# A change to a kernel

A Trainium2 kernel in Tile for eight cores. Each change is traced through the code before it is run; then its result is given, and at the end why.

## The inputs

From the reference program:

~~~python
kernel_name = 'mk_seq_postln_d1_jaxref_r8_444841'
~~~

The reference program's inputs, by name, type and shape, before any split over the cores:

~~~text
L0_attn_x: bfloat16 [4, 1024, 128]
L0_attn_log_A_diag: bfloat16 [128, 16]
L0_attn_B_w: bfloat16 [16, 128]
L0_attn_C_w: bfloat16 [128, 16]
L0_attn_D_vec: bfloat16 [128]
L0_ffn_ln1_w: bfloat16 [128]
L0_ffn_ln1_b: bfloat16 [128]
L0_ffn_ln2_w: bfloat16 [128]
L0_ffn_ln2_b: bfloat16 [128]
L0_ffn_conv_w: bfloat16 [128, 1, 3]
L0_ffn_attn_w: bfloat16 [128, 384]
L0_ffn_proj_w: bfloat16 [128, 128]
L0_ffn_router_w: bfloat16 [128, 4]
L0_ffn_expert_wv: bfloat16 [4, 128, 1024]
L0_ffn_expert_proj: bfloat16 [4, 512, 128]
~~~

## The kernel

This version passes the check below. Parts that the changes do not touch are left out, as marked.

~~~python
import numpy as np
import concourse.bass as bass
import concourse.tile as tile
from concourse import mybir
F32 = mybir.dt.float32
BF = mybir.dt.bfloat16
ALU = mybir.AluOpType
ACTF = mybir.ActivationFunctionType
AX = mybir.AxisListType
EPS = 1e-5
FULL = 31.9
SHIFT = (14.0 * float(np.sqrt(8.0)), -34.0 * float(np.sqrt(8.0)))
S8 = float(1.0 / np.sqrt(8.0))
def input_shard_spec():
    return {"L0_attn_x": (("core_a", "core_b"), None, None)}
def _tables():
    p = np.arange(128)
    ident = np.eye(128, dtype=np.float32)
    l = np.arange(8)
    j = p // 16
    negpow = np.where(l[None] >= j[:, None], -(l[None] - j[:, None]), -1e30).astype(np.float32)
    wscale = -(7 - j)[:, None].astype(np.float32)
# ... lines 23 to 28 left out
    def rope(t):
        fr = t[..., None] * inv
        return [np.cos(fr).reshape(128, -1), np.sin(fr).reshape(128, -1)]
    ck = rope(p[:, None] + 128 * np.arange(8)[None])
    u = np.arange(64)
    bd = (p[:, None] // 8 == np.arange(16)[None]) / 256.0
    dyn = []
    for par in (0, 1):
        msk = np.where(p[:, None] <= 2 * u[None] + par, 3e38, 0.0)
        dyn.append(np.concatenate([msk] + rope(256 * np.arange(4)[None] + 2 * p[:, None] + par) + ck
                                  + [bd, -1.42 - 0.3 * np.log(2.0 * p[:, None] + par + 1.0)], 1))
    return cst, np.stack(dyn).reshape(256, -1).astype(np.float32)
def body(tc, ins, outs, dbg=None):
    nc = tc.nc
    cst_np, dyn_np = _tables()
    V, A, G, T, S = nc.vector, nc.scalar, nc.gpsimd, nc.tensor, nc.sync
# ... lines 45 to 48 left out
    with (
        tc.tile_pool(name="cst", bufs=1) as cp,
        tc.tile_pool(name="work", bufs=2) as wp,
        tc.tile_pool(name="pt", bufs=6) as ppool,
        tc.tile_pool(name="big", bufs=2, space=bass.MemoryType.PSUM) as bigp,
        tc.tile_pool(name="acc", bufs=1, space=bass.MemoryType.PSUM) as accp,
        tc.tile_pool(name="mid", bufs=3, space=bass.MemoryType.PSUM) as midp,
    ):
        def sb(name, shape, dt=F32):
            return cp.tile(shape, dt, name=name)
        def big(name):
            return bigp.tile([128, 1024], F32, name=name, tag="big")
        def mid(name, dt=F32):
            return midp.tile([128, 512 if dt == F32 else 1024], dt, name=name, tag="mid")
        sched = tc.manual_schedule()
        sched.__enter__()
        dma = lambda q, dst, src: q.dma_start(out=dst, in_=src)
        xt = sb("xt", [128, 1024], BF)
        lA = sb("lA", [128, 16], BF)
        Cw = sb("Cw", [128, 16], BF)
        rows = sb("rows", [48, 128], BF)
        rows2 = sb("rows2", [3, 128], BF)
        cst = sb("cst", [128, cst_np.shape[1]])
        convw = sb("convw", [128, 3], BF)
        wqkv = sb("wqkv", [128, 384], BF)
        dyn = sb("dyn", [128, dyn_np.shape[1]])
        projw = sb("projw", [128, 128], BF)
        rtw = sb("rtw", [128, 4], BF)
# ... lines 77 to 79 left out
        dyn_d = nc.inline_tensor(dyn_np, name="dyn_t")
        fold16 = lambda t: t.flatten().rearrange("(g r) -> g r", g=16)
        dma(S, xt[:], x_in[0].rearrange("(c l) d -> c (l d)", l=8))
        dma(A, lA[:], ins["L0_attn_log_A_diag"][:, :])
# ... lines 84 to 105 left out
        def take(n):
            r = cst[:, o[0]:o[0] + n]
            o[0] += n
            return r
        negpow, wscale, d16, negl, d8 = take(8), take(1), take(16), take(8), take(8)
        ident_t = sb("ident", [128, 128])
# ... lines 112 to 122 left out
        V.memset(dec[:, :, 0:1], 0.0)
        hT = sb("hT", [128, 1026])
        V.memset(hT[:, 0:2], 0.0)
        Vst = sb("Vst", [128, 8, 16, 32], BF)
        V.memset(Vst[:, :, :, 16:32], 1.0)
        V.tensor_copy(out=identb[:], in_=ident)
        epsc = sb("epsc", [128, 2])
        G.memset(epsc[:, 0:1], -0.5)
        heat = accp.tile([128, 512], F32, name="heat", tag="O")
        def warmup(n, w=512, heat=heat):
            for _ in range(n):
                T.matmul(heat[:, 0:w], warm[:, 0:128], warm[:, 0:w], start=True, stop=True)
        warmup(5)
        rep = sb("rep", [128, 2, 8, 16], BF)
        V.tensor_copy(out=rep[:, 0], in_=lA[:].unsqueeze(1).to_broadcast([128, 8, 16]))
        G.tensor_copy(out=rep[:, 1], in_=Cw[:].unsqueeze(1).to_broadcast([128, 8, 16]))
        XT = sb("XT", [128, 8, 128], BF)
        ec_ps = mid("ec_ps", BF)
        xTv = [big("xT%d" % h)[:, 0:512].bitcast(BF) for h in range(2)]
        def xt_half(h):
            for l in range(4):
                T.transpose(xTv[h][:, l * 128:(l + 1) * 128], xt[:, (4 * h + l) * 128:(4 * h + l + 1) * 128], identb[:])
            V.tensor_copy(out=XT[:, 4 * h:4 * h + 4].rearrange("p a b -> p (a b)"), in_=xTv[h][:, 0:512])
        xt_half(0)
        warmup(1, 128)
        T.transpose(ec_ps[:, 0:128], rep[:, 0].rearrange("p a b -> p (a b)"), identb[:])
        xt_half(1)
        warmup(1, 256)
        pt_ps = mid("pt_ps", BF)
        T.transpose(pt_ps[:, 0:48], rows[:], identb[0:48, 0:48])
        ET = sb("ET", [128, 128])
# ... lines 154 to 156 left out
        W = sb("W", [128, 128, 16])
        def make_w(q):
            V.tensor_tensor(out=W[:, 32 * q:32 * q + 32], in0=Gf[:, 32 * q:32 * q + 32].unsqueeze(2).to_broadcast([128, 32, 16]),
                            in1=d16.unsqueeze(1).to_broadcast([128, 32, 16]), op=ALU.mult)
        V.tensor_copy(out=Zb[:, 112:128], in_=pt_ps[:, 0:16])
# ... lines 162 to 169 left out
        bt_ps = mid("bt_ps")
        warmup(1, 256)
        for j in range(8):
            T.matmul(bt_ps[:, 0:128], Zb[:, 112 - 16 * j:240 - 16 * j], XT[:, j], start=(j == 0), stop=(j == 7))
        warmup(1)
        def make_dec(q):
            A.copy(out=dec[:, 4 * q:4 * q + 4, 1:128], in_=A8[:, 4 * q:4 * q + 4].unsqueeze(2).to_broadcast([128, 4, 127]))
# ... lines 177 to 187 left out
        CT = sb("CT", [128, 128])
# ... lines 189 to 201 left out
        CA = sb("CA", [128, 16, 8, 8])
        def make_ca(h):
            G.tensor_tensor(out=CA[:, 8 * h:8 * h + 8].rearrange("p g l d -> p (g l) d"),
                            in0=a2[:, 8 * h:8 * h + 8].rearrange("p g l -> p (g l)").unsqueeze(2).to_broadcast([128, 64, 8]),
                            in1=d8.unsqueeze(1).to_broadcast([128, 64, 8]), op=ALU.mult)
        M = sb("M", [128, 8, 128])
        def make_m(l0):
            for l in range(l0, l0 + 4):
                A.activation(M[:, l], ET[:], ACTF.Exp, scale=negpow[:, l:l + 1])
            G.tensor_tensor(out=M[:, l0:l0 + 4], in0=M[:, l0:l0 + 4], in1=CT[:].unsqueeze(1).to_broadcast([128, 4, 128]), op=ALU.mult)
# ... lines 212 to 234 left out
        for i in range(2):
            XK = sb("XK%d" % i, [128, 3, 16, 32], BF)
# ... lines 237 to 250 left out
        GM = sb("GM", [128, 144], BF)
# ... lines 252 to 265 left out
        H = sb("H", [128, 16, 128])
# ... lines 267 to 269 left out
        U = []
        def ustep(q):
            U.append(mid("U%d" % q))
            for k in range(4):
                g = 4 * q + k
                T.matmul(U[q][:, k * 128:(k + 1) * 128], W[:, g * 8:(g + 1) * 8, :].rearrange("p a b -> p (a b)"), Bs, start=True, stop=True)
            V.tensor_tensor_scan(out=H[:, 4 * q:4 * q + 4].rearrange("p a b -> p (a b)"),
                                 data0=dec[:, 4 * q:4 * q + 4].rearrange("p a b -> p (a b)"),
                                 data1=U[q][:], initial=0.0, op0=ALU.mult, op1=ALU.add)
        def hca(q):
            for g in range(4 * q, 4 * q + 4):
                T.matmul(yb[g // 8][:, g % 8 * 64:g % 8 * 64 + 64], H[:, g], CA[:, g].rearrange("p l d -> p (l d)"), start=False, stop=False, skip_group_check=True)
        def skip(b):
            for l in range(8):
                for h in range(2):
                    T.matmul(yv[b][:, :, l, :], XT[:, l], dg[:, h, 64 * b:64 * b + 64], start=(l == 0 and h == 0), stop=False, skip_group_check=True)
        def inchunk(b):
            for l0 in (0, 4):
                T.matmul(yv[b][:, :, l0:l0 + 4, :], Bt, M4[:, 8 * b:8 * b + 8, l0:l0 + 4, :], start=False, stop=(l0 == 4), skip_group_check=True)
# ... lines 289 to 299 left out
        inchunk(1)
        warmup(15)
        st = sb("st", [128, 8, 2, 6])
        mv = sb("mv", [128, 8, 2])
        ysb = sb("ysb", [128, 16, 8, 8])
# ... lines 305 to 307 left out
        for l in range(8):
            V.bn_stats(out=st[:, l, 0], in_=yv[0][:, :, l, :])
        A.copy(out=ysb[:, 0:8].rearrange("p g l d -> p (g l d)"), in_=yb[0][:, 0:512])
        for l in range(8):
            V.bn_stats(out=st[:, l, 1], in_=yv[1][:, :, l, :])
        A.copy(out=ysb[:, 8:16].rearrange("p g l d -> p (g l d)"), in_=yb[1][:, 0:512])
        for l in range(8):
            V.bn_aggr(out=mv[:, l], in_=st[:, l])
        var = sb("var", [128, 2, 8])
        V.tensor_scalar(out=var[:, 0], in0=mv[:, :, 1], scalar1=1.0 + EPS, scalar2=EPS * EPS, op0=ALU.mult, op1=ALU.add)
        V.tensor_scalar(out=var[:, 1], in0=mv[:, :, 1], scalar1=EPS, scalar2=None, op0=ALU.add)
        r = sb("r", [128, 2, 8])
        A.activation(r[:], var[:], ACTF.Sqrt)
        V.reciprocal(out=r[:], in_=r[:])
        mr = sb("mr", [128, 2, 8])
        V.scalar_tensor_tensor(out=mr[:], in0=r[:], scalar=-1.0, in1=mv[:, :, 0].unsqueeze(1).to_broadcast([128, 2, 8]), op0=ALU.mult, op1=ALU.mult)
        h1 = sb("h1", [128, 8, 128])
        ysl = lambda l: ysb[:, :, l, :]
        hd8 = lambda ap: ap.rearrange("p (g d) -> p g d", d=8)
        for l in range(8):
            if l in (1, 4, 6):
# ... lines 329 to 333 left out
        for l in range(8):
            T.transpose(tp[l // 4][:, l % 4 * 128:l % 4 * 128 + 128], h1[:, l], ident)
        warmup(9)
        hTv = hT[:, 2:1026].rearrange("d (c l) -> d l c", l=8)
        def evac(a, h, eng):
            c = slice(32 * a, 32 * a + 32)
            dst, src = hTv[:, 4 * h:4 * h + 4, c], tp[h][:, 0:512].rearrange("d (l c) -> d l c", l=4)[:, :, c]
            if eng is V:
                V.tensor_scalar(out=dst, in0=src, scalar1=lw1, scalar2=lb1, op0=ALU.mult, op1=ALU.add)
            else:
                A.activation(dst, src, ACTF.Identity, scale=lw1, bias=lb1)
# ... lines 345 to 347 left out
        def residual(ls):
            for l in ls:
                G.tensor_scalar(out=hd8(x1[:, l]), in0=ysl(l), scalar1=r[:, 1, l:l + 1], scalar2=mr[:, 1, l:l + 1], op0=ALU.mult, op1=ALU.add)
        def residual_out():
            for a in range(4):
                S.dma_start(out=x1q[:, a, :], in_=x1p[32 * a:32 * a + 32, :, bass.ds(par, 1), :])
        free = [3]
        def need(k):
            while free[0] < k:
                yield
            free[0] -= k
        hd = lambda ap: ap.rearrange("p (h d) -> p h d", d=8)
        bc = lambda ap: ap.unsqueeze(1).to_broadcast([128, 16, 8])
        class Prep:
            def __init__(self, a):
                self.a, self.s0, self.s1 = a, a * 256, a * 256 + 256
                self.XK = XKs[a % 2]
                self.XK2 = self.XK[:, 0:2].rearrange("p b h r -> p (b h) r")
            def wt(self, name, shape, dt=F32):
                return wp.tile(shape, dt, name="%s_%d" % (name, self.a), tag=name)
            def conv_dve(self):
                s0, s1 = self.s0, self.s1
                V.tensor_scalar(out=hc[:, s0:s1], in0=hT[:, s0:s1], scalar1=convf[:, 0:1], scalar2=None, op0=ALU.mult)
                for t in (1, 2):
                    V.scalar_tensor_tensor(out=hc[:, s0:s1], in0=hT[:, s0 + t:s1 + t], scalar=convf[:, t:t + 1], in1=hc[:, s0:s1], op0=ALU.mult, op1=ALU.add)
            def taps_act(self):
                s0, s1 = self.s0, self.s1
                self.tp = [hc[:, s0:s1], self.wt("tap1", [128, 256])[:], self.wt("tap2", [128, 256])[:]]
                for t in range(3):
                    A.activation(self.tp[t], hT[:, s0 + t:s1 + t], ACTF.Copy, scale=convf[:, t:t + 1])
            def taps_pool(self):
                s0, s1 = self.s0, self.s1
                self.tp = [hc[:, s0:s1], self.wt("tap1", [128, 256])[:], self.wt("tap2", [128, 256])[:]]
                for t in range(3):
                    G.tensor_tensor(out=self.tp[t], in0=hT[:, s0 + t:s1 + t], in1=convf[:, t:t + 1].to_broadcast([128, 256]), op=ALU.mult)
            def taps_sum(self):
                G.tensor_add(out=self.tp[0], in0=self.tp[0], in1=self.tp[1])
                G.tensor_add(out=self.tp[0], in0=self.tp[0], in1=self.tp[2])
            def hi(self, copy):
                copy(out=hcb[:, 0, self.s0:self.s1], in_=hc[:, self.s0:self.s1])
            def lo(self, eng):
                eng.tensor_sub(out=hcb[:, 1, self.s0:self.s1], in0=hc[:, self.s0:self.s1], in1=hcb[:, 0, self.s0:self.s1])
            def own(self, copy):
                copy(out=hcq[:, self.a], in_=hcb[:, :, self.s0:self.s1].rearrange("d e (r p) -> d e r p", p=2)[:, :, :, bass.ds(par, 1)])
# ... lines 392 to 404 left out
            def rope_k(self, b):
                a, KQ = self.a, self.KQ
                V.tensor_tensor(out=self.t1[:, b], in0=hd(KQ[b][:, 0:128]), in1=bc(ck4[:, 2 * a + b]), op=ALU.mult)
                V.tensor_tensor(out=self.t2[:, b], in0=hd(KQ[b][:, 128:256]), in1=bc(sk4[:, 2 * a + b]), op=ALU.mult)
            def rope_q(self, b):
                V.tensor_tensor(out=self.u[b][:], in0=hd(self.KQ[b][:, 384:512]), in1=bc((cq4, sq4)[b][:, self.a]), op=ALU.mult)
            def rope(self, b):
                self.rope_k(b)
                self.rope_q(b)
            def v_hi(self):
                for b in (1, 0):
                    A.copy(out=Vst[:, 2 * self.a + b, :, 0:8], in_=self.vv[b])
            def v_lo(self):
                for b in range(2):
                    V.tensor_sub(out=Vst[:, 2 * self.a + b, :, 8:16], in0=self.vv[b], in1=Vst[:, 2 * self.a + b, :, 0:8])
            def k_sum(self, eng):
                eng.tensor_add(out=self.kf[:, 0:2], in0=self.t1[:], in1=self.t2[:])
            def q_sum(self):
                G.tensor_add(out=self.kf[:, 2], in0=self.u[0][:], in1=self.u[1][:])
            def k_hi(self, copy):
                copy(out=self.XK2[:, :, 0:24].rearrange("p x (s d) -> p x s d", d=8)[:, :, 0:3:2],
                     in_=self.kf[:, 0:2].rearrange("p b h d -> p (b h) d").unsqueeze(2).to_broadcast([128, 32, 2, 8]))
            def k_lo(self, eng):
                eng.tensor_sub(out=self.XK2[:, :, 8:16], in0=self.kf[:, 0:2].rearrange("p b h d -> p (b h) d"), in1=self.XK2[:, :, 0:8])
            def q_hi(self):
                G.tensor_copy(out=self.XK[:, 2, :, 0:16].rearrange("p h (s d) -> p h s d", d=8), in_=self.kf[:, 2].unsqueeze(2).to_broadcast([128, 16, 2, 8]))
            def q_lo(self):
                G.tensor_sub(out=self.XK[:, 2, :, 16:24], in0=self.kf[:, 2], in1=self.XK[:, 2, :, 0:8])
            def q_turn(self, kp):
                self.kp = kp
                T.transpose(kp[:, 288:416], self.kf[:, 2].rearrange("p h d -> p (h d)"), ident)
                self.qT = self.wt("qT", [128, 128], BF)
            def q_turned(self, copy):
                copy(out=self.qT[:], in_=self.kp[:, 288:416])
            def moments(self):
                T.matmul(self.kp[:, 144:288], self.qT[:], GM[:], start=True, stop=True)
            def mean2(self):
                self.mu = self.kp[:, 272:288]
                self.mu2 = self.wt("mu2", [128, 16])
                A.activation(self.mu2[:], self.mu, ACTF.Square)
            def power(self):
                pr_ = self.wt("pr", [128, 16, 8])
                V.tensor_tensor(out=pr_[:], in0=hd(self.kp[:, 144:272]), in1=self.kf[:, 2], op=ALU.mult)
                V.tensor_reduce(out=self.n2[:], in_=pr_[:], axis=AX.X, op=ALU.add)
            def shift(self):
                V.tensor_sub(out=self.n2[:], in0=self.n2[:], in1=self.mu2[:])
                V.tensor_scalar(out=self.n2[:], in0=self.n2[:], scalar1=0.0, scalar2=None, op0=ALU.max)
                shi = self.wt("shi", [128, 16], mybir.dt.int32)
                V.tensor_scalar(out=shi[:], in0=self.n2[:].bitcast(mybir.dt.int32), scalar1=0.5, scalar2=float(0x1FBD1DF5), op0=ALU.mult, op1=ALU.add)
                V.scalar_tensor_tensor(out=self.XK[:, 2, :, 24], in0=shi[:].bitcast(F32), scalar=cfew if self.a == 0 else -2.8, in1=self.mu, op0=ALU.mult, op1=ALU.subtract)
            def k_turn(self, kt):
                self.kt = kt
                for m in range(4):
                    for b in range(2):
                        T.transpose(kt[:, m * 256 + b * 128:m * 256 + b * 128 + 128], self.XK[:, b, 4 * m:4 * m + 4, :].rearrange("p h r -> p (h r)"), identb[:])
            def k_stack(self, mh, copy):
                copy(out=Kst[:, mh:mh + 2, self.s0:self.s1], in_=self.kt[:, 256 * mh:256 * mh + 512].rearrange("p (m k) -> p m k", m=2))
            def q_stack_turn(self, qt):
                self.qt = qt
                for m in range(4):
                    T.transpose(qt[:, m * 128:m * 128 + 128], self.XK[:, 2, 4 * m:4 * m + 4, :].rearrange("p h r -> p (h r)"), identb[:])
            def q_stack(self, mh, copy):
                for g in range(4):
                    copy(out=Qbd[32 * g:32 * g + 32, self.a, mh:mh + 2, g], in_=self.qt[32 * g:32 * g + 32, 128 * mh:128 * mh + 256].rearrange("p (m k) -> p m k", m=2))
            def q_blocks(self):
                qs = self.wt("qs", [128, 512], BF)
                V.tensor_copy(out=qs[:], in_=self.qt[:, 0:512])
                for g in range(4):
                    V.tensor_copy(out=Qbd[32 * g:32 * g + 32, self.a, :, g], in_=qs[32 * g:32 * g + 32, :].rearrange("p (m k) -> p m k", m=4))
        def gram(p, kp):
            kb = sb("kb", [128, 2, 128], BF)
            V.tensor_copy(out=kb[:], in_=p.kf[:, 0:2].rearrange("p b h d -> p b (h d)"))
            warmup(2)
            for b in range(2):
                T.matmul(kp[:, 0:128], kb[:, b], kb[:, b], start=(b == 0), stop=(b == 1))
            for b in range(2):
                T.matmul(kp[:, 128:129], kb[:, b], p.XK[:, b, 0, 24:25], start=(b == 0), stop=(b == 1))
        def gram_mask(kp):
            V.tensor_tensor(out=hd(GM[:, 0:128]), in0=hd(kp[:, 0:128]), in1=bd16.unsqueeze(2).to_broadcast([128, 16, 8]), op=ALU.mult)
            V.tensor_scalar(out=GM[:, 128:144], in0=bd16, scalar1=kp[:, 128:129], scalar2=None, op0=ALU.mult)
        def prep_first():
# ... lines 486 to 540 left out
            p.q_stack(2, A.copy)
            st = [{"a": 0, "banks": b} for b in steps(0)]
            phase(st[0])
            q.rope_q(1)
            q.q_sum()
# ... lines 546 to 549 left out
            q.q_turned(V.tensor_copy)
            phase(st[1])
            q.k_hi(A.copy)
            q.q_hi()
# ... lines 554 to 557 left out
            q.power()
            phase(st[2])
            q.shift()
            q.k_turn(mid("kt1", BF))
            phase(None)
            qt1 = mid("qt1", BF)
            q.q_stack_turn(qt1)
# ... lines 565 to 574 left out
            q.q_stack(2, V.tensor_copy)
            phase({"a": 1, "banks": steps(1)[0]})
            G.memset(n2.XK[:, 2, :, 25], SHIFT[1])
            n2.rope_q(0)
# ... lines 579 to 582 left out
            n2.rope_k(1)
            n2.k_sum(G)
            n2.q_turned(V.tensor_copy)
            n2.v_hi()
            n2.v_lo()
            free[0] -= 1
            return n2, n3
        def finish(p):
            p.mean2()
            p.power()
            p.shift()
            free[0] += 1
            yield
            yield from need(1)
            p.k_turn(mid("kt%d" % p.a, BF))
            yield
            for mh in (0, 2):
                p.k_stack(mh, A.copy if p.a == 2 else V.tensor_copy)
            free[0] += 1
            yield from need(1)
            p.q_stack_turn(mid("qt%d" % p.a, BF))
            yield
            if p.a == 2:
                p.q_stack(0, V.tensor_copy)
                p.q_stack(2, V.tensor_copy)
            else:
                p.q_blocks()
            free[0] += 1
        def prep(p):
            a = p.a
            if a == 3:
                yield from need(2)
                p.project([mid("KQ%d_%d" % (a, t)) for t in range(2)])
                yield
                p.rope(0)
                p.rope(1)
                p.v_hi()
                p.v_lo()
                free[0] += 2
                p.k_sum(G)
                p.q_sum()
                yield
            if a == 3:
                yield from need(1)
                p.q_turn(mid("kp%d" % a))
                p.q_turned(V.tensor_copy)
            p.q_hi()
            p.k_hi(G.tensor_copy)
            p.q_lo()
            p.k_lo(G)
            yield
            p.moments()
            yield
            yield from finish(p)
        ob = sb("ob", [128, 4, 128], BF)
        rls = sb("rls", [128, 4, 16])
        okf = sb("okf", [128, 64])
        okb = sb("okb", [128, 64], BF)
        oks = sb("oks", [128, 1])
        flag = sb("flag", [128, 1], BF)
        flags = sb("flags", [128, 8, 1], BF)
        unsafe = sb("unsafe", [1, 1], mybir.dt.int32)
        ev = sb("ev", [128, 4, 8, 128], BF)
        ev2 = sb("ev2", [128, 4, 8, 128], BF)
        ov = out[:, :, :].rearrange("b (a q p) d -> a q b (p d)", a=4, p=2)
        def check_sums(cnt):
            rf = rls[:].rearrange("p a h -> p (a h)")
            G.tensor_scalar(out=okf[:], in0=rf, scalar1=1e-30, scalar2=None, op0=ALU.is_ge)
            G.tensor_scalar(out=okb[:], in0=rf, scalar1=1e30, scalar2=None, op0=ALU.is_le)
            G.tensor_tensor(out=okb[:], in0=okb[:], in1=okf[:], op=ALU.mult)
            yield
            T.matmul(cnt[:, 0:64], ones[:], okb[:], start=True, stop=True)
            yield
            V.tensor_reduce(out=oks[:], in_=cnt[:, 0:64], axis=AX.X, op=ALU.add)
            V.tensor_scalar(out=flag[:], in0=oks[:], scalar1=FULL, scalar2=None, op0=ALU.is_lt)
            yield
        def share(cc, n, dst, src, repeat):
            cc.remote_dma_broadcast_einops(dst, src, remote_sem=cc.sems[n], repeat=repeat)
            cc.wait_inc(cc.sems[n], 16, acquire=[dst])
        def send(cc, a, dst):
            share(cc, a, dst[:, a:a + 1], ob[:, a:a + 1], "R q a d -> S q a R d")
            for i, q in enumerate((S, A) if a >= 2 else (S,)):
                n = 4 if a < 2 else 2
                q.dma_start(out=ov[a][:, n * i:n * i + n], in_=dst[:, a, 2 * n * i:2 * n * i + 2 * n].rearrange("q (b p) d -> q b (p d)", p=2))
        def true_max(a):
            n = 256 * (a + 1)
            mx = wp.tile([128, 16], F32, name="tm%d" % a, tag="tm")
            for h in range(16):
                m, g = h // 4, h % 4
                sp = big("tm%d_%d" % (a, h))
                for k0 in range(0, n, 512):
                    k1 = min(n, k0 + 512)
                    T.matmul(sp[:, k0:k1], Qbd[32 * g:32 * g + 32, a, m, g], Kst[32 * g:32 * g + 32, m, k0:k1], start=True, stop=True)
                V.tensor_tensor(out=sp[:, n - 256:n], in0=sp[:, n - 256:n], in1=mq[:].rearrange("p i k -> p (i k)"), op=ALU.min)
                V.tensor_reduce(out=mx[:, h:h + 1], in_=sp[:, 0:n], axis=AX.X, op=ALU.max)
            V.tensor_scalar(out=Xm[:, :, 26], in0=mx[:], scalar1=-1.0, scalar2=None, op0=ALU.mult)
            V.scalar_tensor_tensor(out=Xm[:, :, 27], in0=mx[:], scalar=-1.0, in1=Xm[:, :, 26], op0=ALU.mult, op1=ALU.subtract)
            qt = mid("tq%d" % a, BF)[:, 0:512]
            for m in range(4):
                T.transpose(qt[:, m * 128:m * 128 + 128], Xm[:, 4 * m:4 * m + 4, :].rearrange("p h r -> p (h r)"), identb[:])
            for g in range(4):
                qv = Qbd[32 * g:32 * g + 32, a, :, g]
                V.tensor_tensor(out=qv, in0=qv, in1=qt[32 * g:32 * g + 32].rearrange("p (m k) -> p m k", m=4), op=ALU.add)
        def true_max_masks():
            V.memset(Xm[:], 0.0)
            V.memset(mq[:, 0], 3e38)
            V.memset(mq[:, 1], -3e38)
            mt = mid("mt", BF)
            T.transpose(mt[:, 0:128], maskb[:], identb[:])
            for i in range(2):
                rows_ = slice(64 * i, 64 * i + 64)
                V.tensor_scalar(out=mq[rows_, i], in0=mt[rows_, 0:128], scalar1=1.5e38, scalar2=2.0, op0=ALU.subtract, op1=ALU.mult)
        def rstd(dst, var):
            V.tensor_scalar(out=dst, in0=var, scalar1=EPS, scalar2=None, op0=ALU.add)
            G.tensor_tensor(out=dst, in0=dst, in1=epsc[:, 0:1], op=ALU.pow)
        def layer_stats(src, nm):
            s6 = wp.tile([128, 6], F32, name="s6" + nm, tag="s6")
            m2 = wp.tile([128, 2], F32, name="m2" + nm, tag="m2")
            rs = wp.tile([128, 1], F32, name="rs" + nm, tag="rs")
            V.bn_stats(out=s6[:], in_=src)
            V.bn_aggr(out=m2[:], in_=s6[:])
            rstd(rs[:], m2[:, 1:2])
            return m2[:, 0:1], rs[:]
        accs, left, got = {}, {}, {}
        def pv(st):
            a, P, banks = st["a"], st["P"], st["banks"]
            fresh = a not in accs
            if fresh:
                accs[a] = accp.tile([128, 512], F32, name="O%d" % a, tag="O")
                left[a] = 16 * (2 * a + 2)
            O = accs[a]
            for b in range(2):
                for m, i, q0, col in banks[b]:
                    w = 128 - q0
                    for g in range(4):
                        h, c = 4 * m + g, col + g * w
                        left[a] -= 1
                        T.matmul(O[q0:128, h * 32:h * 32 + 32], P[:, b, c:c + w], Vst[:, i, h, :],
                                 start=fresh, stop=left[a] == 0, skip_group_check=True)
                        fresh = False
            if left[a] == 0:
                got[a] = norm(a, O)
        def qk(st):
            a, banks = st["a"], st["banks"]
            sp = st["sp"] = big("s%d_%s" % (a, "_".join(str(t) for t in banks[0][0])))
            for b in range(2):
                for m, i, q0, col in banks[b]:
                    w = 128 - q0
                    c0 = b * 512 + col
                    T.matmul(sp[:, c0:c0 + 4 * w].rearrange("p (g k) -> p g k", g=4), Kst[:, m, i * 128:(i + 1) * 128],
                             Qbd[:, a, m, :, q0:128], start=True, stop=True)
        def expo(st):
            a, banks = st["a"], st["banks"]
            sp = st["sp"]
            if st.get("redo"):
                diag(sp[:], st)
            P = st["P"] = ppool.tile([128, 2, 512], BF, name="P%d_%s" % (a, "_".join(str(t) for t in banks[0][0])), tag="P")
            A.activation(P[:].rearrange("p b k -> p (b k)"), sp[:], ACTF.Exp, scale=S8)
        def diag(v, st):
            m, i, q0, col = st["banks"][0][0]
            if i >= 2 * st["a"]:
                w = 128 - q0
                ap = v.rearrange("p (n k) -> p n k", k=w)[:, :, 0:64]
                V.tensor_tensor(out=ap, in0=ap, in1=maskb[:, 0:64].unsqueeze(1).to_broadcast([128, 1024 // w, 64]), op=ALU.min)
        def msk(st):
            diag(st["P"][:].rearrange("p b k -> p (b k)"), st)
        pipe = []
        def phase(new):
            pipe.append(new)
            for fn, st in zip((qk, expo, msk, pv), pipe[::-1]):
                if st is not None:
                    fn(st)
            del pipe[:-3]
        def steps(a):
            d = 2 * a
            out = [[[(m, d, 0, 0)], [(m + 1, d, 0, 0)]] for m in (0, 2)]
            out.append([[(m, d + 1, 64, 0), (m + 1, d + 1, 64, 256)] for m in (0, 2)])
            for m in range(4):
                out += [[[(m, i, 0, 0)], [(m, i + 1, 0, 0)]] for i in range(0, d, 2)]
            return out
        def attn(a):
            for banks in steps(a):
                step(a, banks)
        def norm(a, O):
            O3 = O[:].rearrange("p (h e) -> p h e", e=32)
            rl = rls[:, a]
            V.reciprocal(out=rl, in_=O3[:, :, 16])
            ys = wp.tile([128, 16, 8], F32, name="ys%d" % a, tag="ys")
            V.tensor_reduce(out=ys[:], in_=O3[:, :, 0:16].rearrange("p h (t d) -> p h d t", t=2), axis=AX.X, op=ALU.add)
            V.tensor_tensor(out=ys[:], in0=ys[:], in1=rl.unsqueeze(2).to_broadcast([128, 16, 8]), op=ALU.mult)
            if dbg: dbg("ys%d" % a, ys[:].rearrange("p h d -> p (h d)"))
            return ys
        held = [True]
        def tail(a):
            while a not in got:
                yield
            ys = got[a]
            last = a == 3
            E = V if last else G
            def wt(name, shape, dt=F32):
                return wp.tile(shape, dt, name="%s_%d" % (name, a), tag=name)
            yield from need(1)
            t0 = mid("t0_%d" % a)
            T.transpose(t0[:, 0:128], ys[:].rearrange("p h d -> p (h d)"), ident)
            yield "T0"
            yT = wt("yT", [128, 128])
            V.tensor_copy(out=yT[:], in_=t0[:, 0:128])
            yield "yT"
            T.matmul(t0[:, 128:256], yT[:], projf[:], start=True, stop=True)
            yield "proj"
            x2 = wt("x2", [128, 128])
            V.tensor_add(out=x2[:], in0=t0[:, 128:256], in1=x1q[:, a])
            free[0] += 1
            if dbg: dbg("x2_%d" % a, x2[:])
            mu, rs = layer_stats(x2[:], "a%d" % a)
            yield "x2"
            xs = wt("xs", [128, 128])
            if not last:
                G.tensor_add(out=xs[:], in0=x2[:], in1=x1q[:, a])
            yield
            z = wt("z", [128, 128])
            V.tensor_scalar(out=z[:], in0=x2[:], scalar1=mu, scalar2=rs, op0=ALU.subtract, op1=ALU.mult)
            h2 = wt("h2", [128, 128])
            h2b = wt("h2b", [128, 128], BF)
            G.tensor_mul(out=h2[:], in0=z[:], in1=ln2f[:, 0:128])
            G.tensor_add(out=h2b[:], in0=h2[:], in1=ln2f[:, 128:256])
            if last:
                G.tensor_add(out=xs[:], in0=x2[:], in1=x1q[:, a])
            yield "z"
            yield from need(1)
            t1 = mid("t1_%d" % a)
            T.transpose(t1[:, 0:128], z[:], ident)
            yield "Tz"
            hTt = wt("hTt", [128, 128])
            V.tensor_scalar(out=hTt[:], in0=t1[:, 0:128], scalar1=ln2cf[:, 0:1], scalar2=ln2cf[:, 1:2], op0=ALU.mult, op1=ALU.add)
            yield "hT"
            T.matmul(t1[:, 128:132], hTt[:], rtf[:], start=True, stop=True)
            yield "rt"
            mx = wt("mx", [128, 1])
            V.tensor_reduce(out=mx[:], in_=t1[:, 128:132], axis=AX.X, op=ALU.max)
            mk = wt("mk", [128, 4])
            V.tensor_scalar(out=mk[:], in0=t1[:, 128:132], scalar1=mx[:], scalar2=None, op0=ALU.is_ge)
            free[0] += 1
            hb4 = wt("hb4", [128, 4, 128], BF)
            for e in range(4):
                if last and e % 2:
                    A.activation(hb4[:, e], h2b[:], ACTF.Copy, scale=mk[:, e:e + 1])
                else:
                    V.tensor_scalar(out=hb4[:, e], in0=h2b[:], scalar1=mk[:, e:e + 1], scalar2=None, op0=ALU.mult)
            yield "mk"
            yield from need(1)
            hm_ps = mid("hm%d" % a, BF)
            for e in (0, 2, 1, 3):
                T.transpose(hm_ps[:, e * 128:(e + 1) * 128], hb4[:, e], identb[:])
            yield "hmT"
            hm = wt("hms", [128, 4, 128], BF)
            V.tensor_copy(out=hm[:].rearrange("p e t -> p (e t)"), in_=hm_ps[:, 0:512])
            free[0] += 1
            yield "hm"
            while a == 2 and held:
                yield
            th = wt("th", [128, 512])
            gs = wt("gs", [128, 512])
            ac = wt("ac", [128, 4, 128], BF)
            acf = ac[:].rearrange("p f t -> p (f t)")
            n = 2 if last else 1
            w = 512 // n
            if last:
                g_ps = [big("g%d_%d" % (a, k)) for k in range(2)]
                yield from need(2)
                v_ps = [mid("v%d_%d" % (a, k)) for k in range(2)]
            elif a == 2:
                g_ps, v_ps = [big("g%d" % a)], [big("v%d" % a)]
            else:
                yield from need(2)
                g_ps, v_ps = [mid("g%d" % a)], [mid("v%d" % a)]
            for part in range(2):
                for ft in range(4):
                    f0 = part * 512 + ft * 128
                    dst = (g_ps, v_ps)[part][ft * 128 // w][:, ft * 128 % w:ft * 128 % w + 128]
                    for e in range(4):
                        T.matmul(dst, wv[:, e, f0:f0 + 128], hm[:, e], start=(e == 0), stop=(e == 3))
                    if ft % 2 == 1:
                        yield "gv"[part] + str(ft // 2)
                        if part == 0 and (last or ft == 3):
                            k = ft * 128 // w
                            A.activation(th[:, k * w:k * w + w], g_ps[k][:, 0:w], ACTF.Tanh, scale=0.5)
                            yield "~th%d" % k
                if part == 0:
                    for k in range(n):
                        V.scalar_tensor_tensor(out=gs[:, k * w:k * w + w], in0=th[:, k * w:k * w + w], scalar=1.0, in1=g_ps[k][:, 0:w], op0=ALU.add, op1=ALU.mult)
                    yield "~gs"
            for k in range(n):
                V.scalar_tensor_tensor(out=acf[:, k * w:k * w + w], in0=gs[:, k * w:k * w + w], scalar=0.5, in1=v_ps[k][:, 0:w], op0=ALU.mult, op1=ALU.mult)
            if a != 2:
                free[0] += 2
            yield "ac"
            yield
            if last:
                yield from need(1)
                po = [mid("po%d_0" % a)[:, 0:256], big("po%d_1" % a)[:, 0:256]]
            else:
                yield from need(2)
                po = [mid("po%d_%d" % (a, i))[:, 0:256] for i in range(2)]
            for i in range(2):
                for ft in range(4):
                    T.matmul(po[i], ac[:, ft], ep[:, ft, 2 * i:2 * i + 2].rearrange("p e c -> p (e c)"), start=(ft == 0), stop=(ft == 3))
                yield "~po%d" % i
            yield
            for e in range(4):
                pe_ = po[e // 2][:, e % 2 * 128:e % 2 * 128 + 128]
                if a == 2:
                    sel = wp.tile([128, 128], F32, name="sel%d" % e, tag="sel%d" % e)
                    A.activation(sel[:], pe_, ACTF.Copy, scale=mk[:, e:e + 1])
                    G.tensor_add(out=xs[:], in0=xs[:], in1=sel[:])
                else:
                    V.scalar_tensor_tensor(out=xs[:], in0=pe_, scalar=mk[:, e:e + 1], in1=xs[:], op0=ALU.mult, op1=ALU.add)
                if e % 2:
                    yield "~sel%d" % (e // 2)
            free[0] += 1 if last else 2
            mu, rs = layer_stats(xs[:], "b%d" % a)
            yield "st"
            yield
            V.tensor_scalar(out=ob[:, a], in0=xs[:], scalar1=mu, scalar2=rs, op0=ALU.subtract, op1=ALU.mult)
            yield "~ob"
        def advance(gens, times=1):
            for _ in range(times):
                for g in list(gens):
                    if next(g, "end") == "end":
                        gens.remove(g)
        if True:
            n2, n3 = prep_first()
            pr = [None, None, prep(n2), prep(n3)]
            sched.__exit__(None, None, None)
            gone = set()
            cx = tc.collective(replica_groups=[list(range(8))], shared_outs=[ev[:], flags[:]], sems=5)
            cc = cx.__enter__()
            def tail_send(a):
                yield from tail(a)
                send(cc, a, ev)
            tl = [tail_send(a) for a in range(4)]
            plan = [[], [pr[2]] * 3, [tl[0], pr[3], tl[1]], [tl[0], tl[1], tl[2]]]
            def turn(g):
                while True:
                    at = next(g, "end")
                    if not (at or "").startswith("~"):
                        return at
            def work(gens):
                for g in list(gens):
                    if g in gone or turn(g) == "end":
                        gone.add(g)
                        gens.remove(g)
            for a in range(1, 4):
                while pr[a] is not None and pr[a] not in gone:
                    work([pr[a]])
                bg = list(plan[a])
                for banks in steps(a)[a == 1:]:
                    phase({"a": a, "banks": banks})
                    work(bg)
            for _ in range(40):
                work(bg)
            held.clear()
            two, three = tl[2], tl[3]
            def run(g, *to):
                for label in to:
                    for _ in range(50):
                        if next(g, label) == label:
                            break
                    else:
                        raise AssertionError(label)
            with tc.manual_schedule():
                phase(None)
                phase(None)
                run(two, "g0")
                phase(None)
                run(two, "g1")
                cnt = accp.tile([128, 512], F32, name="cnt", tag="O")
                check = check_sums(cnt)
                heat_up = lambda n: warmup(n, 448, cnt[:, 64:512])
                next(check)
                run(three, "T0")
                heat_up(1)
                run(two, "~th0")
                run(three, "yT")
                run(two, "~gs")
                run(three, "proj")
                run(two, "v0", "v1")
                next(check)
                run(three, "x2")
                run(two, "ac")
                heat_up(2)
                run(three, "z", "Tz")
                next(check)
                run(three, "hT")
                share(cc, 4, flags[:], flag[:], "R q f -> S q R f")
                run(two, "~po0")
                run(three, "rt")
                run(two, "~po1", "~sel0")
                heat_up(2)
                run(three, "mk")
                run(two, "~sel1")
                run(three, "hmT")
                heat_up(1)
                run(three, "hm")
                run(two, "st")
                run(three, "g0", "~th0", "g1", "~th1", "~gs", "v0", "v1", "ac")
                run(two, "end")
                V.tensor_reduce(out=unsafe[:], in_=flags[0:1, :, 0], axis=AX.X, op=ALU.max)
                run(three, "end")
            cx.__exit__(None, None, None)
            bad = nc.values_load(unsafe[0:1, 0:1], min_val=0, max_val=1)
            with tc.If(bad > 0):
                accs.clear(), left.clear(), got.clear(), pipe.clear()
                true_max_masks()
                for a in range(4):
                    true_max(a)
                    for banks in steps(a):
                        phase({"a": a, "banks": banks, "redo": True})
                    for _ in range(3):
                        phase(None)
                    for _ in tail(a):
                        pass
                with tc.collective(replica_groups=[list(range(8))], shared_outs=[ev2[:]], sems=4) as c2:
                    for a in range(4):
                        send(c2, a, ev2)
def kernel(tc, ins, outs):
    body(tc, ins, outs)
~~~

## The check

Each version is built for the chip and then run in the instruction-level simulator with its race detector on. The run must end, and the outputs must be finite and agree with the reference within bounds. A version can fail by a data race, a semaphore race, a deadlock, NaN or inf, wrong values, a read of memory that it has not written, or a refusal by the build. The simulator fills memory that was never written with NaN and refuses most reads of bytes that still belong to an earlier tile. Tile gives a tile its slot at its first write; tiles of one tag take their slots in the order in which the code first writes them, while other ready work may be reordered; a deadlock over slots is found when the kernel is built. The race detector takes semaphore waits and drains, with what follows from them, as order. Queue order serves between TensorE's matmuls and transposes, except in the row-tile case below; on another engine it does not order a compute instruction's write after an earlier compute instruction's read, whatever the distance. It also counts as data races, when nothing orders them, two engines on one PSUM bank and 32-partition quadrant, reads included; two matmuls from different row tiles of one tiling mode into one bank and quadrant; and two Pool instructions in which different Q7 cores both read or both write the same 16 partitions, the cores being counted from each operand's start partition. A wait on an engine's compute instruction covers its earlier compute instructions. Most reads of SBUF or PSUM bytes last written under another tensor's name are refused, padding included.

## Change 1, to the kernel above

~~~diff
--- before.py
+++ after.py
@@ -913,7 +913,6 @@
         if True:
             n2, n3 = prep_first()
             pr = [None, None, prep(n2), prep(n3)]
-            sched.__exit__(None, None, None)
             gone = set()
             cx = tc.collective(replica_groups=[list(range(8))], shared_outs=[ev[:], flags[:]], sems=5)
             cc = cx.__enter__()
@@ -950,46 +949,46 @@
                             break
                     else:
                         raise AssertionError(label)
-            with tc.manual_schedule():
-                phase(None)
-                phase(None)
-                run(two, "g0")
-                phase(None)
-                run(two, "g1")
-                cnt = accp.tile([128, 512], F32, name="cnt", tag="O")
-                check = check_sums(cnt)
-                heat_up = lambda n: warmup(n, 448, cnt[:, 64:512])
-                next(check)
-                run(three, "T0")
-                heat_up(1)
-                run(two, "~th0")
-                run(three, "yT")
-                run(two, "~gs")
-                run(three, "proj")
-                run(two, "v0", "v1")
-                next(check)
-                run(three, "x2")
-                run(two, "ac")
-                heat_up(2)
-                run(three, "z", "Tz")
-                next(check)
-                run(three, "hT")
-                share(cc, 4, flags[:], flag[:], "R q f -> S q R f")
-                run(two, "~po0")
-                run(three, "rt")
-                run(two, "~po1", "~sel0")
-                heat_up(2)
-                run(three, "mk")
-                run(two, "~sel1")
-                run(three, "hmT")
-                heat_up(1)
-                run(three, "hm")
-                run(two, "st")
-                run(three, "g0", "~th0", "g1", "~th1", "~gs", "v0", "v1", "ac")
-                run(two, "end")
-                V.tensor_reduce(out=unsafe[:], in_=flags[0:1, :, 0], axis=AX.X, op=ALU.max)
-                run(three, "end")
+            phase(None)
+            phase(None)
+            run(two, "g0")
+            phase(None)
+            run(two, "g1")
+            cnt = accp.tile([128, 512], F32, name="cnt", tag="O")
+            check = check_sums(cnt)
+            heat_up = lambda n: warmup(n, 448, cnt[:, 64:512])
+            next(check)
+            run(three, "T0")
+            heat_up(1)
+            run(two, "~th0")
+            run(three, "yT")
+            run(two, "~gs")
+            run(three, "proj")
+            run(two, "v0", "v1")
+            next(check)
+            run(three, "x2")
+            run(two, "ac")
+            heat_up(2)
+            run(three, "z", "Tz")
+            next(check)
+            run(three, "hT")
+            share(cc, 4, flags[:], flag[:], "R q f -> S q R f")
+            run(two, "~po0")
+            run(three, "rt")
+            run(two, "~po1", "~sel0")
+            heat_up(2)
+            run(three, "mk")
+            run(two, "~sel1")
+            run(three, "hmT")
+            heat_up(1)
+            run(three, "hm")
+            run(two, "st")
+            run(three, "g0", "~th0", "g1", "~th1", "~gs", "v0", "v1", "ac")
+            run(two, "end")
+            V.tensor_reduce(out=unsafe[:], in_=flags[0:1, :, 0], axis=AX.X, op=ALU.max)
+            run(three, "end")
             cx.__exit__(None, None, None)
+            sched.__exit__(None, None, None)
             bad = nc.values_load(unsafe[0:1, 0:1], min_val=0, max_val=1)
             with tc.If(bad > 0):
                 accs.clear(), left.clear(), got.clear(), pipe.clear()
~~~

### Trace

1. The diff, in order.
 - Hunk 1 removes `sched.__exit__(None, None, None)` after `prep_first()`. The manual schedule now stays open over the collective's opening and the loops over `a` in 1..3, with their `phase` and `work(bg)` calls. Tags in play there are big (2 slots), O (1), mid (3), P (6) and the `work` tags (2 each).
 - Hunk 2 drops the inner `with tc.manual_schedule():` and dedents its body. The statements and their order stay the same.
 - Hunk 3 closes `sched` after `cx.__exit__`, before `values_load`. No operand, shape or index changes.

2. Effect. Between the two old manual blocks the scheduler could move ready work past work that lacked a slot. Under the manual schedule the code's order is kept there. The question is then whether each tile's first write, in code order, finds a slot whose earlier holder has no access left. Prep_first and project are partly left out; nothing below needs their unseen lines except that `free[0]` starts a = 2 at 3 (`free = [3]`, the shown `-= 1` in prep_first is given back by `finish`).

3. O tag. `pv` writes `O%d` first with `fresh`, and `norm(a, O)` is emitted in the call where `left[a] == 0`. The next `a`'s first `pv` comes at least one phase later, after all reads of the old tile. One slot is enough in code order.

4. Big and P. `phase` emits `qk(new)`, `expo(prev)`, `msk`, `pv`. At `qk` of step k the tile of k-2 has had its `expo` in phase k-1, so two slots serve. P lives from `expo` to `pv` two phases later, so at most three of six are held. `g2` and `v2` in big are held back by `while a == 2 and held`, until after the loops. These close.

5. Mid in code order, together with the turns. `steps(2)` gives 2 + 1 + 4·2 = 11 phases, `steps(3)` gives 15. The list for a = 2 is `[tl[0], pr[3], tl[1]]`. `got[1]` appears in phase 3, because `pv` lags `qk` by three phases.
 - Phase 1: tail 0 takes one (T0, free 2), prep 3 takes two (free 0). Phase 2: yT; prep 3 returns two. Phase 3: proj; prep 3 takes kp, tail 1 takes t0_1 (free 0).
 - Phase 4: tail 0 reaches x2 (free 1). Phase 5: tail 0 writes `xs_0`; prep 3 returns kp (free 2). Phase 6: z of tail 0; k_turn (free 1); tail 1 x2 (free 2).
 - Phase 7: tail 0 Tz (free 1); prep 3 returns kt and takes qt; tail 1 writes `xs_1`. Phase 8: tail 0 hT; prep 3 ends (free 2); tail 1 z. Phase 9: rt; tail 1 Tz (free 1). Phase 10: tail 0 mk (free 2); tail 1 hT. Phase 11: tail 0 hmT (free 1); tail 1 rt.
 Each `need` precedes the writes and each return follows the last reads, so mid never exceeds three. This tag closes as well.

6. The same turns for a = 3, with `[tl[0], tl[1], tl[2]]`.
 - Phase 1: tail 0 hm (free 2), tail 1 mk (free 3). Phase 2: tail 0 takes g and v, "g0" (free 1); tail 1 hmT (free 0). Phase 3: tail 0 g1; tail 1 hm (free 1); `got[2]` now exists, so tail 2 takes t0_2 (free 0).
 - Phase 4: tail 0 passes "~th0" and "~gs" to v0; tail 1 is blocked in `need(2)`; tail 2 yT. Phase 5: tail 0 v1; tail 2 proj.
 - Phase 6: tail 0 ac (free 2); tail 1 takes two, g0; tail 2 x2 (free 1).
 - Phase 7: tail 0 only yields; tail 1 g1; tail 2 emits `G.tensor_add(out=xs[:], in0=x2[:], in1=x1q[:, a])`, the first write of `xs_2`.

7. Is a slot of tag xs free at that first write? `wt` names the tag `xs` in pool `work`, `bufs=2`. `xs_0` was written in phase 5 of a = 2 and `xs_1` in phase 7. Both still have accesses ahead: `V.scalar_tensor_tensor(out=xs[:], in0=pe_, ... in1=xs[:]`, then `layer_stats(xs[:], "b%d" % a)`, then `V.tensor_scalar(out=ob[:, a], in0=xs[:]`. Tail 0 has at phase 7 just passed "ac"; po, sel, st and ob are all emitted in later turns, and `need(2)` with free 1 delays them further. So three xs tiles are live in code order, against two slots.

8. Could per-engine queues still untangle this, since `xs_2` is written on Pool and the last reads of `xs_0` are on VectorE? `ob[:, 0]` needs `rs`, which comes from `rstd`: `G.tensor_tensor(out=dst, in0=dst, in1=epsc[:, 0:1], op=ALU.pow)`. That Pool instruction of tail 0 is emitted after the Pool write of `xs_2`. The Trainium skill states that GpSimd's queue is strict FIFO. Pool waits at `xs_2` for the release of `xs_0`; the release waits for ob of tail 0; ob waits for a `pow` behind `xs_2` on Pool. That is a cycle. Taking `xs_1`'s slot instead does not help, as tail 1 is further behind and has the same `pow`.

9. Did the old code meet the same shortage? Tail 2's add was then outside both manual blocks, and the scheduler could leave it waiting and place tails 0 and 1 first. That freedom is what hunk 1 takes away.

10. Does the count hang on the margin? Tail 0 starts no earlier than phase 1 of a = 2 and would need about four more turns before tail 2's seventh-phase turn. A lower starting `free` only slows tail 0. The order is fixed by the Python generators, so it does not vary with timing.

11. Other tags: `x2`, `yT` and `z` of tails 0 and 1 have their last reads before tail 2's first writes. The later block has only tails 2 and 3 in it, and its text is unchanged.

12. Weighing: no new access or operand arises, so races, values and unwritten reads come after the slot cycle. The cycle over tag xs is certain on the one order the manual schedule permits, and would be met while the kernel is built. The forecast is a deadlock.

Verdict before the run: it deadlocks (chance of passing: 4 in 100).

### Result

The version deadlocked.

~~~text
concourse.bass_interp.DeadlockException: Deadlock detected!
Tile xs_2_1414 (needed by I-1415, InstTensorTensor from kernel.py::801) is waiting for a slot of tag 'xs' of pool 'work' (bufs=2); all of that tag's slots are held by xs_0_1044, xs_1_1124.
If the tiles on a line above must be live at the same time, raise bufs= for their tag or give some of them another tag.
Core 0, ins I-1443, InstTensorTensor from kernel.py::807 deadlocked waiting for instruction I-1415, InstTensorTensor from kernel.py::801 to start in instruction I-1443
Core 0, ins I-1444, InstTensorTensor from kernel.py::808 deadlocked waiting for instruction I-1443, InstTensorTensor from kernel.py::807 to complete in instruction I-1444
Core 0, ins I-1531, InstTensorTensor from kernel.py::697 deadlocked waiting for instruction I-1444, InstTensorTensor from kernel.py::808 to start in instruction I-1531
Core 0, ins I-1547, InstTensorScalarPtr from kernel.py::831 deadlocked waiting for instruction I-1444, InstTensorTensor from kernel.py::808 to complete in instruction I-1547
Core 0, ins I-1548, InstTensorScalarPtr from kernel.py::831 deadlocked waiting for instruction I-1444, InstTensorTensor from kernel.py::808 to complete in instruction I-1548
Core 0, ins I-1548, InstTensorScalarPtr from kernel.py::831 deadlocked waiting for instruction I-1547, InstTensorScalarPtr from kernel.py::831 to start in instruction I-1548
Core 0, ins I-1549, InstTensorScalarPtr from kernel.py::831 deadlocked waiting for instruction I-1548, InstTensorScalarPtr from kernel.py::831 to start in instruction I-1549
Core 0, ins I-1550, InstTensorScalarPtr from /opt
~~~

## Trying a fix

Step 7 found this fault: `xs_2_1414`, needed by I-1415 at line 801, is tail 2's `G.tensor_add` into `xs`, while `xs_0_1044` and `xs_1_1124` hold both slots of tag `xs`. Step 8's cycle follows from that. Hunk 1 set it off; a further slot for tail 2 keeps the change.

~~~diff
--- before.py
+++ after.py
@@ -797,5 +797,5 @@
             mu, rs = layer_stats(x2[:], "a%d" % a)
             yield "x2"
-            xs = wt("xs", [128, 128])
+            xs = wt("xsb" if a == 2 else "xs", [128, 128])
             if not last:
                 G.tensor_add(out=xs[:], in0=x2[:], in1=x1q[:, a])
~~~

Tail 2 gets its own tag, so tails 0 and 1 fit the two `xs` slots, and tail 3 comes after both have ended. Recounted by turns, `mk_2` is written in phase 12 of a = 3, just after the last `sel` of tail 0; `rs`, `m2` and mid fit too. The new tag costs 1 KiB per partition, which should fit. What remains is a tag in left-out lines or the longer manual schedule round the collective; both look small. Chance of passing: 86 in 100.

The patched version passed the check.

The run confirms that one more tag for tail 2 ends the slot deadlock and that the left-out lines do not bring up another fault; the patched version was not run on a chip. The patch cures the fault and keeps the change whole. It gives up 1 KiB per partition, half of it a slot that `xs_2` alone never fills. The space total rested on left-out lines until the run.

## Why change 1 failed

A tile gets its slot at its first write, as the check's text says, and under a manual schedule those writes keep the code's order. When more tiles of one tag are live in that order than its `bufs`, the next first write waits for a release, and the build deadlocks if that release needs work queued behind the waiting write. Here `xs_2` waits on Pool for a slot of tag `xs`, and the releases of `xs_0` and `xs_1` need `pow` instructions that stand behind it on Pool. Before the change the loops over `a` lay outside both manual blocks, so other ready work could go ahead of the waiting add.

On a chip. The build stops while the instructions are being ordered, so no program exists and nothing reaches a chip.

On a chip. The build stops while the instructions are being ordered, so no program exists and nothing reaches a chip.

The trace in hindsight. Steps 7 and 8 decided it, and the patched version bears them out: a separate tag for tail 2 was enough.

Step 1 counts three hunks; the diff has two, and the new `sched.__exit__` stands at the end of the second.

Step 11 is true of the three tags it names, but it leaves `mk` and `h2b` untested. Carried on, the turns of step 6 clear both. `h2b_1` is last read in phase 1 of a = 3, and tail 2 writes `h2b` in phase 8. `mk_0` is last read before "~sel1" of tail 0 in phase 12, ahead of tail 2's `mk` in the same phase. The patched version passed with both tags as they were.

Step 2 takes `free[0]` as 3 at the start of a = 2 without seeing the left-out lines of `prep_first`, and the turn table of steps 5 and 6 rests on that. The result settles that tail 2's add does come before the release of `xs_0`.

To carry over. When a change widens a manual schedule, over interleaved generators above all, count for every shared tag the tiles live in code order against `bufs`. Where they exceed it, look whether the releasing work, or anything it waits for, is queued behind the blocked first write.
